# A change to a kernel

A Trainium2 kernel in Tile for eight cores. Each change is traced through the code before it is run; then its result is given, and at the end why.

## The inputs

From the reference program:

~~~python
kernel_name = 'mk_decoder_preln_d1_seqx_r8_41138e'
~~~

The reference program's inputs, by name, type and shape, before any split over the cores:

~~~text
x: bfloat16 [32, 64, 512]
ctx_1024: bfloat16 [32, 64, 128]
mask_SxS2_ff0: bfloat16 [64, 64]
L0_attn_in_proj_w: bfloat16 [18560, 512]
L0_attn_conv_w: bfloat16 [10240, 1, 4]
L0_attn_conv_b: bfloat16 [10240]
L0_attn_dt_bias: bfloat16 [128]
L0_attn_A_log: bfloat16 [128]
L0_attn_D: bfloat16 [128]
L0_attn_norm_w: bfloat16 [8192]
L0_attn_out_w: bfloat16 [512, 8192]
L0_ffn_A: bfloat16 [4, 16, 512]
L0_ffn_B: bfloat16 [4, 512, 16]
L0_ffn_Wr: bfloat16 [4, 512]
~~~

## The kernel

This version passes the check below.

~~~python
import concourse.bass as bass
from concourse import mybir
from concourse.masks import make_identity
AF = mybir.ActivationFunctionType
ALU = mybir.AluOpType
AX = mybir.AxisListType
BF = mybir.dt.bfloat16
F32 = mybir.dt.float32
CORES = ("core_a", "core_b", "hbm")
GROUPS = [list(range(8))]
EPS = 1e-5
def input_shard_spec():
    return {
        "x": (CORES, None, None),
        "ctx_1024": (CORES, None, None),
        "L0_attn_dt_bias": (CORES,),
        "L0_attn_A_log": (CORES,),
        "L0_attn_D": (CORES,),
        "L0_attn_norm_w": (CORES,),
        "L0_attn_out_w": (None, CORES),
    }
def kernel(tc, ins, outs):
    nc = tc.nc
    out = outs[0]
    x_in = ins["x"]
    w_in = ins["L0_attn_in_proj_w"]
    cw_in = ins["L0_attn_conv_w"]
    cb_in = ins["L0_attn_conv_b"]
    V, S, G, T = nc.vector, nc.scalar, nc.gpsimd, nc.tensor
    from contextlib import ExitStack
    with ExitStack() as es:
        cst = es.enter_context(tc.sbuf_pool(name="cst", bufs=1))
        wk = es.enter_context(tc.sbuf_pool(name="wk", bufs=2))
        prt = es.enter_context(tc.sbuf_pool(name="prt", bufs=1))
        raw_es = ExitStack()
        raw = raw_es.enter_context(tc.sbuf_pool(name="raw", bufs=1))
        pp = es.enter_context(tc.psum_pool(name="pp", bufs=2))
        def psA(shape, dt=F32, name="psA"):
            return pp.tile(shape, dt, tag="A", bufs=2, name=name)
        def psS(shape, dt=F32, name="psS"):
            return pp.tile(shape, dt, tag="S", bufs=2, name=name)
        x_raw = cst.tile([128, 2, 512], BF, name="x_raw")
        nc.sync.dma_start(out=x_raw[:], in_=x_in[:, :, :].rearrange("(q s) t c -> (s t) q c", q=2))
        pid = nc.sync.partition_id()
        w_raw = raw.tile([128, 18, 512], BF, name="w_raw")
        wdt_raw = raw.tile([16, 512], BF, name="wdt_raw")
        cw = cst.tile([128, 10, 4], BF, name="cw")
        cbBC = cst.tile([128, 2], BF, name="cbBC")
        ow_raw = raw.tile([128, 4, 1024], BF, name="ow_raw")
        nc.sync.dma_start(out=w_raw[:, 16, :], in_=w_in[bass.ds(pid * 128 + 16384, 128), :])
        nc.sync.dma_start(out=w_raw[:, 17, :], in_=w_in[bass.ds(pid * 128 + 17408, 128), :])
        wx = w_in[bass.ds(pid * 1024 + 8192, 1024), :].rearrange("(c p) h -> p c h", p=128)
        wz = w_in[bass.ds(pid * 1024, 1024), :].rearrange("(c p) h -> p c h", p=128)
        nc.sync.dma_start(out=w_raw[:, 8:12, :], in_=wx[:, 0:4, :])
        nc.sync.dma_start(out=wdt_raw[:], in_=w_in[bass.ds(pid * 16 + 18432, 16), :])
        nc.sync.dma_start(out=w_raw[:, 12:16, :], in_=wx[:, 4:8, :])
        nc.sync.dma_start(out=cw[:, 8, :], in_=cw_in[bass.ds(pid * 128 + 8192, 128), :, :].rearrange("p o k -> p (o k)"))
        nc.sync.dma_start(out=cw[:, 9, :], in_=cw_in[bass.ds(pid * 128 + 9216, 128), :, :].rearrange("p o k -> p (o k)"))
        nc.sync.dma_start(out=cw[:, 0:8, :], in_=cw_in[bass.ds(pid * 1024, 1024), :, :].rearrange("(c p) o k -> p c (o k)", p=128))
        nc.sync.dma_start(out=w_raw[:, 0:8, :], in_=wz)
        nc.sync.dma_start(out=cbBC[:, 0:1], in_=cb_in[bass.ds(pid * 128 + 8192, 128)].unsqueeze(1))
        nc.sync.dma_start(out=cbBC[:, 1:2], in_=cb_in[bass.ds(pid * 128 + 9216, 128)].unsqueeze(1))
        cbx = cst.tile([128, 8, 64], BF, name="cbx")
        V.memset(cbx[:], 0.0)
        for r in range(2):
            nc.sync.dma_start(out=cbx[64 * r:64 * r + 1, :, :],
                              in_=cb_in[bass.ds(pid * 1024, 1024)].rearrange("(c r d) -> r c d", r=2, d=64)[r:r + 1])
        nc.sync.dma_start(out=ow_raw[:], in_=ins["L0_attn_out_w"][:, :].rearrange("(c p) k -> p c k", p=128))
        dtb = cst.tile([128, 16], BF, name="dtb")
        alog = cst.tile([128, 16], BF, name="alog")
        dsk = cst.tile([128, 16], BF, name="dsk")
        for t_, nm in ((alog, "L0_attn_A_log"), (dtb, "L0_attn_dt_bias"), (dsk, "L0_attn_D")):
            S.dma_start(out=t_[:], in_=ins[nm][:].unsqueeze(0).broadcast_to([128, 16]))
        nw = cst.tile([128, 8], BF, name="nw")
        ctxr = cst.tile([128, 4, 128], BF, name="ctxr")
        msk = cst.tile([128, 64], BF, name="msk")
        fa = cst.tile([68, 512], BF, name="fa")
        fb = cst.tile([128, 4, 4, 16], BF, name="fb")
        nc.sync.dma_start(out=nw[:], in_=ins["L0_attn_norm_w"][:].rearrange("(c p) -> p c", p=128))
        for r in range(2):
            nc.sync.dma_start(out=ctxr[64 * r:64 * r + 64], in_=ins["ctx_1024"][:, :, :].rearrange("s t c -> t s c"))
        for r in range(2):
            nc.sync.dma_start(out=msk[64 * r:64 * r + 64], in_=ins["mask_SxS2_ff0"][:, :])
        nc.sync.dma_start(out=fa[0:64, :], in_=ins["L0_ffn_A"][:, :, :].rearrange("e r f -> (e r) f"))
        nc.sync.dma_start(out=fa[64:68, :], in_=ins["L0_ffn_Wr"][:, :])
        for e in range(4):
            nc.sync.dma_start(out=fb[:, :, e, :], in_=ins["L0_ffn_B"][e].rearrange("(c p) r -> p c r", p=128))
        ident = cst.tile([128, 128], BF, name="ident")
        make_identity(nc, ident[:])
        mhalf = cst.tile([128, 1], F32, name="mhalf")
        G.memset(mhalf[:], -0.5)
        trig = cst.tile([128, 128], BF, name="trig")
        G.memset(trig[:], 1.0)
        G.affine_select(out=trig[:], in_=trig[:], pattern=[[-1, 128]], compare_op=ALU.is_gt, fill=0.0, base=0, channel_multiplier=1)
        G.memset(trig[64:128, 0:64], 0.0)
        tri = cst.tile([128, 64], BF, name="tri")
        G.memset(tri[:], 1.0)
        for r in range(2):
            G.affine_select(out=tri[64 * r:64 * r + 64, :], in_=tri[64 * r:64 * r + 64, :], pattern=[[1, 64]],
                            compare_op=ALU.is_ge, fill=0.0, base=0, channel_multiplier=-1)
        onez = cst.tile([128, 64], BF, name="onez")
        G.memset(onez[:], 0.0)
        for r in range(2):
            G.memset(onez[64 * r:64 * r + 1, :], 1.0)
        XP, BP = [], []
        for b in range(1):
            t_ = cst.tile([128, 8, 8, 67], BF, name=f"xp{b}")
            G.memset(t_[:, :, :, 0:3], 0.0)
            XP.append(t_)
            t2 = cst.tile([128, 2, 8, 67], BF, name=f"bp{b}")
            G.memset(t2[:, :, :, 0:3], 0.0)
            BP.append(t2)
        es.enter_context(tc.manual_schedule(engines={mybir.EngineType.PE, mybir.EngineType.Activation, mybir.EngineType.DVE}))
        def ln_stats(src, n=128):
            st = wk.tile([n, 6], F32, tag="ln_st", name="ln_st")
            mv = wk.tile([n, 2], F32, tag="ln_mv", name="ln_mv")
            rs = wk.tile([n, 1], F32, tag="ln_rs", name="ln_rs")
            V.bn_stats(st[:], src)
            V.bn_aggr(mv[:], st[:])
            V.tensor_scalar(rs[:], mv[:, 1:2], EPS, None, op0=ALU.add)
            G.tensor_tensor(rs[:], rs[:], mhalf[0:n, :], op=ALU.pow)
            return mv, rs
        def ln_apply(src, dst, mv, rs):
            V.tensor_scalar(dst, src, mv[:, 0:1], rs[:, 0:1], op0=ALU.subtract, op1=ALU.mult)
        xn = raw.tile([128, 2, 512], BF, name="xn")
        snd = [raw.tile([128, 512], BF, name=f"snd{q}") for q in range(2)]
        xT = [cst.tile([128, 8, 4, 128], BF, name=f"xT{q}") for q in range(2)]
        lst = [ln_stats(x_raw[:, q, :]) for q in range(2)]
        for q in range(2):
            ln_apply(x_raw[:, q, :], xn[:, q, :], *lst[q])
            tp = psA([128, 4, 128], BF, name="tp")
            for k in range(4):
                T.transpose(tp[:, k, :], xn[:, q, 128 * k:128 * k + 128], ident[:])
            V.tensor_copy(snd[q][:], tp[:].rearrange("p k t -> p (k t)"))
            with tc.collective(replica_groups=GROUPS, shared_outs=[xT[q][:]], sems=1) as cc:
                inc = cc.remote_dma_broadcast_einops(
                    xT[q][:].rearrange("p r k t -> p r (k t)"), snd[q][:],
                    remote_sem=cc.sems[0], repeat="R p c -> S p R c")
                cc.wait_inc(cc.sems[0], inc, acquire=[xT[q][:]])
        I2 = cst.tile([128, 64], BF, name="I2")
        V.tensor_tensor(I2[:], ident[:, 0:64], ident[:, 64:128], op=ALU.add)
        I4 = cst.tile([128, 32], BF, name="I4")
        V.tensor_tensor(I4[:], I2[:, 0:32], I2[:, 32:64], op=ALU.add)
        Aneg = cst.tile([128, 16], F32, name="Aneg")
        S.activation(Aneg[:], alog[:], AF.Exp)
        V.tensor_scalar(Aneg[:], Aneg[:], -1.0, None, op0=ALU.mult)
        WT = cst.tile([128, 4, 18, 128], BF, name="WT")
        WdT = cst.tile([128, 4, 16], BF, name="WdT")
        npr = [0]
        def wprep(c):
            tp = pp.tile([128, 4, 128], BF, tag=("A", "E")[npr[0] // 2 % 2], bufs=2, name="tp")
            for k in range(4):
                T.transpose(tp[:, k, :], w_raw[:, c, 128 * k:128 * k + 128], ident[:])
            if npr[0] % 2:
                S.copy(WT[:, :, c, :], tp[:])
            else:
                V.tensor_copy(WT[:, :, c, :], tp[:])
            npr[0] += 1
        for c in (16, 17, 8, 9, 10, 11):
            wprep(c)
        tp = psS([128, 4, 16], BF, name="tpd")
        for k in range(4):
            T.transpose(tp[:, k, :], wdt_raw[:, 128 * k:128 * k + 128], ident[0:16, 0:16])
        V.tensor_copy(WdT[:], tp[:])
        for c in (12, 13, 14, 15):
            wprep(c)
        dts, dAs = [], []
        def dtcalc(pc):
            pd = psS([128, 8, 16], F32, name="pd")
            for t in range(8):
                for k in range(4):
                    T.matmul(pd[:, t, :], xT[pc][:, t, k, :], WdT[:, k, :], start=(k == 0), stop=(k == 3))
            v = wk.tile([128, 8, 16], F32, name="dtv", bufs=1)
            V.tensor_tensor(v[:], pd[:], dtb[:].unsqueeze(1).broadcast_to([128, 8, 16]), op=ALU.add)
            dt = cst.tile([128, 8, 16], F32, name=f"dt{pc}")
            av = wk.tile([128, 8, 16], F32, name="dtav", bufs=1)
            V.scalar_tensor_tensor(av[:], v[:], -1.0, v[:], op0=ALU.mult, op1=ALU.max)
            S.activation(av[:], av[:], AF.Exp, scale=-1.0)
            S.activation(av[:], av[:], AF.Ln, bias=1.0)
            V.scalar_tensor_tensor(dt[:], v[:], 0.0, av[:], op0=ALU.max, op1=ALU.add)
            dA = cst.tile([128, 8, 16], BF, name=f"dA{pc}")
            V.tensor_tensor(dA[:], dt[:], Aneg[:].unsqueeze(1).broadcast_to([128, 8, 16]), op=ALU.mult)
            dts.append(dt)
            dAs.append(dA)
        cwf = cst.tile([128, 2, 4], F32, name="cwf")
        V.tensor_copy(cwf[:], cw[:, 8:10, :])
        cbf = cst.tile([128, 2], F32, name="cbf")
        dgx = cst.tile([128, 4, 8, 64], BF, name="dgx")
        for k in range(4):
            G.tensor_tensor(dgx[:, k], I2[:].unsqueeze(1).broadcast_to([128, 8, 64]),
                            cw[:, 0:8, k].unsqueeze(2).broadcast_to([128, 8, 64]), op=ALU.mult)
        triE = cst.tile([128, 64, 16], BF, name="triE")
        V.tensor_copy(triE[:], tri[:].unsqueeze(2).broadcast_to([128, 64, 16]))
        DI = cst.tile([128, 16, 64], BF, name="DI")
        G.tensor_tensor(DI[:], I2[:].unsqueeze(1).broadcast_to([128, 16, 64]),
                        dsk[:].unsqueeze(2).broadcast_to([128, 16, 64]), op=ALU.mult)
        OWT = cst.tile([128, 8, 4, 128], BF, name="OWT")
        nwf = cst.tile([128, 8], F32, name="nwf")
        def owprep():
            V.tensor_copy(nwf[:], nw[:])
            for c in range(8):
                tp = psS([128, 4, 128], BF, name="tp")
                for k in range(4):
                    T.transpose(tp[:, k, :], ow_raw[:, k, 128 * c:128 * c + 128], ident[:])
                V.tensor_scalar(OWT[:, c], tp[:], nwf[:, c:c + 1], None, op0=ALU.mult)
                yield
        bd = cst.tile([128, 4], BF, name="bd")
        msk4d = cst.tile([128, 64], BF, name="msk4d")
        kT = raw.tile([128, 16, 64], BF, name="kT")
        Kb = cst.tile([128, 16, 4, 64], BF, name="Kb")
        Vb = cst.tile([128, 32, 2, 17], BF, name="Vb")
        fAT = cst.tile([128, 4, 68], BF, name="fAT")
        fBT = cst.tile([64, 4, 128], BF, name="fBT")
        crep = raw.tile([64, 32, 4, 16], BF, name="crep")
        def attn_consts():
            for r in range(2):
                G.memset(bd[64 * r:64 * r + 64, :], 1.0)
                G.affine_select(out=bd[64 * r:64 * r + 64, :], in_=bd[64 * r:64 * r + 64, :], pattern=[[-16, 4]], compare_op=ALU.is_ge, fill=0.0, base=0, channel_multiplier=1)
                G.affine_select(out=bd[64 * r:64 * r + 64, :], in_=bd[64 * r:64 * r + 64, :], pattern=[[16, 4]], compare_op=ALU.is_ge, fill=0.0, base=15, channel_multiplier=-1)
            G.tensor_copy(crep[:], ctxr[0:64].rearrange("p s (g d) -> p (s g) d", d=16).unsqueeze(2).broadcast_to([64, 32, 4, 16]))
            G.memset(Vb[:], 0.0)
            for r in range(2):
                G.tensor_copy(Vb[64 * r:64 * r + 64, :, r, 0:16], ctxr[64 * r:64 * r + 64].rearrange("p s (g d) -> p (s g) d", d=16))
                G.memset(Vb[64 * r:64 * r + 64, :, r, 16:17], 1.0)
            V.tensor_scalar(msk4d[:], msk[:], 4.0, None, op0=ALU.mult)
            yield
            crepf = crep[:].rearrange("p a b d -> p (a b d)")
            for s in range(4):
                tp = psS([128, 4, 64], F32, name="tpk")
                for ct in range(4):
                    o_ = (s * 4 + ct) * 128
                    T.matmul(tp[:, ct, :], crepf[:, o_:o_ + 128], ident[0:64, 0:64], start=True, stop=True)
                V.tensor_copy(kT[:, 4 * s:4 * s + 4, :], tp[:])
                G.tensor_tensor(Kb[:, 4 * s:4 * s + 4], kT[:, 4 * s:4 * s + 4, :].unsqueeze(2).broadcast_to([128, 4, 4, 64]),
                                bd[:].unsqueeze(1).unsqueeze(3).broadcast_to([128, 4, 4, 64]), op=ALU.mult)
                yield
            tp = psS([128, 4, 68], BF, name="tpf")
            for k in range(4):
                T.transpose(tp[:, k, :], fa[:, 128 * k:128 * k + 128], ident[0:68, 0:68])
            V.tensor_copy(fAT[:], tp[:])
            yield
            tp = psS([64, 4, 128], BF, name="tpf2")
            for k in range(4):
                T.transpose(tp[:, k, :], fb[:, k].rearrange("p e r -> p (e r)"), ident[:])
            V.tensor_copy(fBT[:], tp[:])
            yield
        part = [prt.tile([128, 8, 512], BF, name="part0"), None]
        ev = [None, None]
        class Q:
            pass
        def mkq(qi):
            q = Q()
            q.pc, q.hf = qi // 2, qi % 2
            q.xT = xT[q.pc][:, 4 * q.hf:4 * q.hf + 4]
            q.xp, q.bp = XP[0], BP[0]
            q.dt = dts[q.pc][:, 4 * q.hf:4 * q.hf + 4]
            q.dA = dAs[q.pc][:, 4 * q.hf:4 * q.hf + 4]
            q.bc = wk.tile([128, 2, 512], BF, name="bc")
            q.sz = wk.tile([128, 8, 512], BF, name="sz", bufs=1)
            q.xs = wk.tile([128, 4, 1024], BF, name="xs", bufs=1)
            q.L = [None] * 4
            q.xdt = [None] * 4
            q.py = [None] * 4
            q.g = [None] * 4
            return q
        def inproj(q, c):
            ps = psA([128, 512], F32, name="pin")
            for k in range(4):
                T.matmul(ps[:], WT[:, k, c, :], q.xT[:, :, k, :], start=(k == 0), stop=(k == 3))
            return ps
        def do_bc(q):
            for b in range(2):
                ps = inproj(q, 16 + b)
                S.copy(q.bp[:, b, :, 3:67], ps[:].rearrange("p (s t) -> p s t", t=64))
            q.ac = [wk.tile([128, 8, 64], F32, name="bcac", bufs=2) for _ in range(2)]
        def bcconv(q):
            for b in range(2):
                ac = q.ac[b]
                V.tensor_scalar(ac[:], q.bp[:, b, :, 0:64], cwf[:, b, 0:1], None, op0=ALU.mult)
                yield
                for k in range(1, 4):
                    V.scalar_tensor_tensor(ac[:], q.bp[:, b, :, k:k + 64], cwf[:, b, k:k + 1], ac[:], op0=ALU.mult, op1=ALU.add)
                    yield
        def do_bcsilu(q):
            for b in range(2):
                S.activation(q.bc[:, b, :], q.ac[b][:].rearrange("p s t -> p (s t)"), AF.Silu, bias=cbf[:, b:b + 1])
        def do_x(q, c):
            ps = inproj(q, 8 + c)
            S.copy(q.xp[:, c, :, 3:67], ps[:].rearrange("p (s t) -> p s t", t=64))
        def do_z(q, c):
            ps = inproj(q, c)
            S.activation(q.sz[:, c, :], ps[:], AF.Silu)
        def do_rh(q, t):
            rh = wk.tile([128, 64, 16], BF, name="rh")
            V.tensor_tensor(rh[:], triE[:], q.dA[:, t].unsqueeze(1).broadcast_to([128, 64, 16]), op=ALU.mult)
            return rh
        def do_e(q, t):
            rh = do_rh(q, t)
            L = wk.tile([128, 16, 64], BF, name="L", bufs=6)
            for e in range(2):
                pe = pp.tile([128, 32, 16], F32, tag=f"cv{e}", bufs=1, name="pe")
                T.matmul(pe[:], trig[:], rh[:, 32 * e:32 * e + 32, :], start=True, stop=True)
                S.activation(L[:, :, 32 * e:32 * e + 32], pe[:].rearrange("p i h -> p h i"), AF.Exp)
            q.L[t] = L
        def do_cb(q, t):
            pcb = psS([128, 64], F32, name="pcb")
            for s in range(2):
                o_ = t * 128 + s * 64
                T.matmul(pcb[64 * s:64 * s + 64, :], q.bc[:, 0, o_:o_ + 64], q.bc[:, 1, o_:o_ + 64], start=True, stop=True)
            cbm = wk.tile([128, 64], BF, name="cbm")
            V.tensor_tensor(cbm[:], pcb[:], tri[:], op=ALU.mult)
            L = q.L[t]
            V.tensor_tensor(L[:], L[:], cbm[:].unsqueeze(1).broadcast_to([128, 16, 64]), op=ALU.mult)
        def do_conv(q, t):
            pc_ = [pp.tile([128, 512], F32, tag=(f"cv{r}" if t % 2 == 0 else "E"), bufs=(1 if t % 2 == 0 else 2), name=f"cv{r}") for r in range(2)]
            for s in range(2):
                for r in range(2):
                    T.matmul(pc_[r][64 * s:64 * s + 64, :], onez[64 * r:64 * r + 64, :],
                             cbx[64 * r:64 * r + 64].rearrange("p c d -> p (c d)"), start=True, stop=False, skip_group_check=True)
            for c in range(8):
                for k in range(4):
                    for r in range(2):
                        for s in range(2):
                            T.matmul(pc_[r][64 * s:64 * s + 64, 64 * c:64 * c + 64],
                                     q.xp[64 * r:64 * r + 64, c, 2 * t + s, k:k + 64],
                                     dgx[64 * r:64 * r + 64, k, c, :], start=False, stop=(k == 3), skip_group_check=True)
            for r in range(2):
                S.activation(q.xs[:, t].rearrange("p (c r d) -> p r c d", r=2, d=64)[:, r],
                             pc_[r][:].rearrange("p (c d) -> p c d", d=64), AF.Silu)
            xdt = wk.tile([128, 16, 64], BF, name="xdt", bufs=5)
            V.tensor_tensor(xdt[:], q.xs[:, t].rearrange("p (h d) -> p h d", d=64),
                            q.dt[:, t].unsqueeze(2).broadcast_to([128, 16, 64]), op=ALU.mult)
            q.xdt[t] = xdt
        def do_y(q, t):
            py = [pp.tile([128, 8, 64], F32, tag="E", bufs=2, name="py") for s in range(2)]
            xdt, L = q.xdt[t], q.L[t]
            for c in range(8):
                for kind in range(2):
                    for s in range(2):
                        for r in range(2):
                            h = 2 * c + r
                            sl = slice(64 * s, 64 * s + 64)
                            if kind == 0:
                                T.matmul(py[s][64 * r:64 * r + 64, c, :], xdt[sl, h, :], L[sl, h, :], start=True, stop=False, skip_group_check=True)
                            else:
                                T.matmul(py[s][64 * r:64 * r + 64, c, :], q.xs[sl, t, 64 * h:64 * h + 64], DI[sl, h, :], start=False, stop=True, skip_group_check=True)
            g = wk.tile([128, 8, 128], BF, name="g")
            for s in range(2):
                o_ = t * 128 + s * 64
                V.tensor_tensor(g[:, :, 64 * s:64 * s + 64], py[s][:], q.sz[:, :, o_:o_ + 64], op=ALU.mult)
            q.g[t] = g
        def do_out(q, t):
            g = q.g[t]
            pg = psS([128, 32], F32, name="pg")
            po = psS([128, 512], F32, name="po")
            for c in range(8):
                for j in range(4):
                    T.matmul(pg[32 * j:32 * j + 32, :], g[:, c, 32 * j:32 * j + 32], g[:, c, 32 * j:32 * j + 32],
                             start=(c == 0), stop=(c == 7), tile_position=(0, 32 * j), skip_group_check=True)
            for c in range(8):
                T.matmul(po[:], g[:, c, :], OWT[:, c].rearrange("p k m -> p (k m)"), start=(c == 0), stop=(c == 7))
            dsc = wk.tile([128, 32], BF, name="dsc")
            ss = wk.tile([128, 1], F32, name="ss")
            V.scalar_tensor_tensor(dsc[:], pg[:], 1.0, I4[:], op0=ALU.mult, op1=ALU.mult, accum_out=ss[:])
            V.tensor_scalar(ss[:], ss[:], 1.0 / 1024, EPS, op0=ALU.mult, op1=ALU.add)
            G.tensor_tensor(ss[:], ss[:], mhalf[:], op=ALU.pow)
            S.activation(part[q.pc][:, 4 * q.hf + t, :], po[:], AF.Copy, scale=ss[:, 0:1])
        reds = [None, None]
        def rscat(pc):
            red = wk.tile([128, 512], BF, name="red", bufs=2)
            with tc.collective(replica_groups=GROUPS, shared_outs=[red[:]], shared_ins=[part[pc][:]], sems=1) as cc:
                inc = cc.remote_dma_broadcast_einops(red[:], part[pc][:], remote_sem=cc.sems[0],
                                                     reduce="R p S c -> S p c", op=ALU.add)
                cc.wait_inc(cc.sems[0], inc, acquire=[red[:]], acquire_for_writing=[part[pc][:]])
            reds[pc] = red
        def tail(pc):
            red = reds[pc]
            x1 = wk.tile([128, 512], F32, name="x1", bufs=1)
            V.tensor_tensor(x1[:], red[:], x_raw[:, pc, :], op=ALU.add)
            qn = wk.tile([128, 512], BF, name="qn", bufs=1)
            st = ln_stats(x1[:])
            ln_apply(x1[:], qn[:], *st)
            yield
            tq = psS([128, 4, 128], BF, name="tq")
            for k in range(4):
                T.transpose(tq[:, k, :], qn[:, 128 * k:128 * k + 128], ident[:])
            qT = wk.tile([128, 4, 128], BF, name="qT", bufs=1)
            V.tensor_copy(qT[:], tq[:])
            yield
            x2 = wk.tile([128, 512], F32, name="x2", bufs=1)
            prs = [None] * 4
            pv = [None]
            def av(ct):
                pr = prs[ct]
                tpp = psA([128, 4, 128], BF, name="tpp")
                for j in range(4):
                    T.transpose(tpp[:, j, :], pr[:, 128 * j:128 * j + 128], ident[:])
                pT = wk.tile([128, 4, 128], BF, name="pT")
                S.copy(pT[:], tpp[:])
                return pT
            def av2(ct, pT):
                if ct % 2 == 0:
                    pv[0] = psS([128, 16, 17], F32, name="pv")
                for j in range(4):
                    hp = (ct % 2) * 4 + j
                    gidx = 2 * ct + j // 2
                    for s in range(2):
                        T.matmul(pv[0][64 * s:64 * s + 64, 2 * hp:2 * hp + 2, :], pT[:, j, 64 * s:64 * s + 64],
                                 Vb[:, (2 * pc + s) * 8 + gidx], start=True, stop=True, skip_group_check=True)
                if ct % 2 == 1:
                    b = ct // 2
                    rc = wk.tile([128, 16], F32, name="rc")
                    V.reciprocal(rc[:], pv[0][:, :, 16])
                    ob = wk.tile([128, 16, 16], F32, name="ob", bufs=1)
                    V.tensor_tensor(ob[:], pv[0][:, :, 0:16], rc[:].unsqueeze(2).broadcast_to([128, 16, 16]), op=ALU.mult)
                    V.tensor_tensor(x2[:, 256 * b:256 * b + 256], ob[:].rearrange("p h d -> p (h d)"), x1[:, 256 * b:256 * b + 256], op=ALU.add)
            def sc(ct):
                ps = [pp.tile([128, 4, 64], F32, tag=f"cv{r}", bufs=1, name=f"sc{r}") for r in range(2)]
                for r in range(2):
                    for s in range(2):
                        sl = slice(64 * s, 64 * s + 64)
                        T.matmul(ps[r][sl], ident[64 * r:64 * r + 64, 64 * r:64 * r + 64], msk4d[64 * r:64 * r + 64, :].unsqueeze(1).broadcast_to([64, 4, 64]), start=True, stop=False, skip_group_check=True)
                for r in range(2):
                    for s in range(2):
                        sl = slice(64 * s, 64 * s + 64)
                        T.matmul(ps[r][sl], qT[64 * r:64 * r + 64, ct, sl], Kb[64 * r:64 * r + 64, (2 * pc + s) * 4 + ct], start=False, stop=True, skip_group_check=True)
                mx = wk.tile([128, 8], F32, name="mx")
                sb = wk.tile([128, 8, 64], F32, name="sb", bufs=2)
                for r in range(2):
                    V.tensor_reduce(mx[:, 4 * r:4 * r + 4], ps[r][:], axis=AX.X, op=ALU.max)
                    V.tensor_tensor(sb[:, 4 * r:4 * r + 4], ps[r][:], mx[:, 4 * r:4 * r + 4].unsqueeze(2).broadcast_to([128, 4, 64]), op=ALU.subtract)
                pr = wk.tile([128, 512], BF, name="pr")
                S.activation(pr[:], sb[:].rearrange("p h t -> p (h t)"), AF.Exp, scale=0.25)
                prs[ct] = pr
            sc(0)
            yield
            sc(1)
            yield
            pT0 = av(0)
            yield
            sc(2)
            av2(0, pT0)
            yield
            pT1 = av(1)
            yield
            sc(3)
            av2(1, pT1)
            yield
            pT2 = av(2)
            yield
            av2(2, pT2)
            pT3 = av(3)
            yield
            av2(3, pT3)
            fn = wk.tile([128, 512], BF, name="fn", tag="qn", bufs=1)
            st = ln_stats(x2[:])
            ln_apply(x2[:], fn[:], *st)
            yield
            tq = psS([128, 4, 128], BF, name="tq")
            for k in range(4):
                T.transpose(tq[:, k, :], fn[:, 128 * k:128 * k + 128], ident[:])
            fT = wk.tile([128, 4, 128], BF, name="fT", tag="qT", bufs=1)
            V.tensor_copy(fT[:], tq[:])
            yield
            pm = psS([128, 68], F32, name="pm")
            for k in range(4):
                T.matmul(pm[:], fT[:, k, :], fAT[:, k, :], start=(k == 0), stop=(k == 3))
            lg = wk.tile([128, 8], F32, name="lg")
            V.memset(lg[:], -1e30)
            V.tensor_copy(lg[:, 0:4], pm[:, 64:68])
            m8 = wk.tile([128, 8], F32, name="m8")
            V.max(m8[:], lg[:])
            hs = wk.tile([128, 1], F32, name="hs")
            V.tensor_scalar(hs[:], m8[:, 0:1], m8[:, 1:2], -0.5, op0=ALU.add, op1=ALU.mult)
            th = wk.tile([128, 4], F32, name="th")
            S.activation(th[:], lg[:, 0:4], AF.Tanh, bias=hs[:, 0:1])
            sel = wk.tile([128, 4], F32, name="sel")
            V.tensor_scalar(sel[:], lg[:, 0:4], m8[:, 1:2], 2.0, op0=ALU.is_ge, op1=ALU.mult)
            V.scalar_tensor_tensor(th[:], th[:], 1.0, sel[:], op0=ALU.add, op1=ALU.mult)
            mg = wk.tile([128, 4, 16], BF, name="mg")
            V.tensor_tensor(mg[:], pm[:, 0:64].rearrange("p (e r) -> p e r", r=16), th[:].unsqueeze(2).broadcast_to([128, 4, 16]), op=ALU.mult)
            yield
            tm = psS([64, 128], BF, name="tm")
            T.transpose(tm[:], mg[:].rearrange("p e r -> p (e r)"), ident[:])
            mT = wk.tile([64, 128], BF, name="mT")
            V.tensor_copy(mT[:], tm[:])
            yield
            pdl = psS([128, 512], F32, name="pdl")
            T.matmul(pdl[:], mT[:], fBT[:].rearrange("p k m -> p (k m)"), start=True, stop=True)
            x3 = wk.tile([128, 512], BF, name="x3", bufs=2)
            V.tensor_tensor(x3[:], pdl[:], x2[:], op=ALU.add)
            with tc.collective(replica_groups=GROUPS, shared_outs=[ev[pc][:]], sems=1) as cc:
                inc = cc.remote_dma_broadcast_einops(ev[pc][:], x3[:], remote_sem=cc.sems[0], repeat="R p c -> S p R c")
                cc.wait_inc(cc.sems[0], inc, acquire=[ev[pc][:]])
            o4 = out[:, :, :].rearrange("(r q s) t c -> q (s t) r c", q=2, s=2)
            nc.sync.dma_start(out=o4[pc], in_=ev[pc][:])
        def step(gen, n=1):
            for _ in range(n):
                if gen is not None:
                    next(gen, None)
        def X(q, fn=None, side=None):
            fn = list(fn or [])
            bg = None
            def f(n=1):
                for _ in range(n):
                    if fn:
                        fn.pop(0)()
            f()
            do_bc(q)
            bg = bcconv(q)
            f(2)
            for c in range(8):
                do_x(q, c)
                step(bg)
                step(side)
                if c % 2 == 1:
                    f(2)
                    do_e(q, c // 2)
            f(len(fn))
            step(bg, 9)
        def Z(q, side=None):
            do_bcsilu(q)
            for t in range(4):
                do_conv(q, t)
                do_z(q, 2 * t)
                step(side)
                do_cb(q, t)
                do_z(q, 2 * t + 1)
                step(side)
        def yo(q):
            Y, O = (lambda t: (lambda: do_y(q, t))), (lambda t: (lambda: do_out(q, t)))
            return [Y(0), Y(1), O(0), Y(2), O(1), Y(3), O(2), O(3)]
        dtcalc(0)
        q0 = mkq(0)
        def wz_gen():
            V.tensor_copy(cbf[:], cbBC[:])
            for c in range(8):
                wprep(c)
                yield
        X(q0, side=wz_gen())
        ow = owprep()
        Z(q0, side=ow)
        step(ow, 9)
        ac = attn_consts()
        dtcalc(1)
        q1 = mkq(1)
        X(q1, fn=yo(q0), side=ac)
        step(ac, 9)
        raw_es.close()
        late = es.enter_context(tc.sbuf_pool(name="late", bufs=1, reuse_waits="tile"))
        part[1] = late.tile([128, 8, 512], BF, name="part1")
        for i in range(2):
            ev[i] = late.tile([128, 8, 512], BF, name=f"ev{i}")
        Z(q1)
        q2 = mkq(2)
        X(q2, fn=yo(q1))
        rscat(0)
        Z(q2)
        q3 = mkq(3)
        tg = tail(0)
        step(tg, 2)
        X(q3, fn=yo(q2), side=tg)
        do_bcsilu(q3)
        do_conv(q3, 0)
        step(tg)
        for c in range(0, 3):
            do_z(q3, c)
        do_conv(q3, 1)
        step(tg)
        do_cb(q3, 0)
        for c in range(3, 6):
            do_z(q3, c)
        do_cb(q3, 1)
        do_conv(q3, 2)
        step(tg)
        do_z(q3, 6)
        do_z(q3, 7)
        step(tg)
        do_y(q3, 0)
        do_cb(q3, 2)
        do_conv(q3, 3)
        step(tg)
        do_y(q3, 1)
        do_out(q3, 0)
        do_cb(q3, 3)
        do_y(q3, 2)
        do_out(q3, 1)
        do_y(q3, 3)
        do_out(q3, 2)
        do_out(q3, 3)
        rscat(1)
        step(tg, 30)
        for _ in tail(1):
            pass
~~~

## The check

Each version is built for the chip and then run in the instruction-level simulator with its race detector on. The run must end, and the outputs must be finite and agree with the reference within bounds. A version can fail by a data race, a semaphore race, a deadlock, NaN or inf, wrong values, a read of memory that it has not written, or a refusal by the build. The simulator fills memory that was never written with NaN and refuses most reads of bytes that still belong to an earlier tile. Tile gives a tile its slot at its first write; tiles of one tag take their slots in the order in which the code first writes them, while other ready work may be reordered; a deadlock over slots is found when the kernel is built.

## Change 1, to the kernel above

~~~diff
--- before.py
+++ after.py
@@ -212,7 +212,12 @@
         fAT = cst.tile([128, 4, 68], BF, name="fAT")
         fBT = cst.tile([64, 4, 128], BF, name="fBT")
         crep = raw.tile([64, 32, 4, 16], BF, name="crep")
+        nident = cst.tile([128, 128], BF, name="nident")
+        ones = raw.tile([128, 128], BF, name="ones")
+        nsA = cst.tile([128, 68], F32, name="nsA")
         def attn_consts():
+            V.tensor_scalar(nident[:], ident[:], -1.0, None, op0=ALU.mult)
+            V.memset(ones[:], 1.0)
             for r in range(2):
                 G.memset(bd[64 * r:64 * r + 64, :], 1.0)
                 G.affine_select(out=bd[64 * r:64 * r + 64, :], in_=bd[64 * r:64 * r + 64, :], pattern=[[-16, 4]], compare_op=ALU.is_ge, fill=0.0, base=0, channel_multiplier=1)
@@ -242,7 +247,11 @@
             tp = psS([64, 4, 128], BF, name="tpf2")
             for k in range(4):
                 T.transpose(tp[:, k, :], fb[:, k].rearrange("p e r -> p (e r)"), ident[:])
-            V.tensor_copy(fBT[:], tp[:])
+            V.tensor_scalar(fBT[:], tp[:], 2.0, None, op0=ALU.mult)
+            tp = psS([128, 68], F32, name="tps")
+            for k in range(4):
+                T.matmul(tp[:], ones[:], fAT[:, k, :], start=(k == 0), stop=(k == 3))
+            V.tensor_scalar(nsA[:], tp[:], -1.0, None, op0=ALU.mult)
             yield
         part = [prt.tile([128, 8, 512], BF, name="part0"), None]
         ev = [None, None]
@@ -373,13 +382,18 @@
                                                      reduce="R p S c -> S p c", op=ALU.add)
                 cc.wait_inc(cc.sems[0], inc, acquire=[red[:]], acquire_for_writing=[part[pc][:]])
             reds[pc] = red
-        def tail(pc):
+        def tail(pc, last):
             red = reds[pc]
             x1 = wk.tile([128, 512], F32, name="x1", bufs=1)
             V.tensor_tensor(x1[:], red[:], x_raw[:, pc, :], op=ALU.add)
             qn = wk.tile([128, 512], BF, name="qn", bufs=1)
             st = ln_stats(x1[:])
             ln_apply(x1[:], qn[:], *st)
+            x2 = wk.tile([128, 512], F32, name="x2", bufs=1)
+            x2b = wk.tile([128, 512], BF, name="x2b", bufs=1)
+            st2 = wk.tile([128, 2, 6], F32, name="st2", bufs=1)
+            t72 = wk.tile([128, 72], F32, name="t72", bufs=1)
+            V.memset(t72[:, 68:72], -1e30)
             yield
             tq = psS([128, 4, 128], BF, name="tq")
             for k in range(4):
@@ -387,98 +401,101 @@
             qT = wk.tile([128, 4, 128], BF, name="qT", bufs=1)
             V.tensor_copy(qT[:], tq[:])
             yield
-            x2 = wk.tile([128, 512], F32, name="x2", bufs=1)
-            prs = [None] * 4
-            pv = [None]
-            def av(ct):
-                pr = prs[ct]
+            scp, prs, pTs, pv = [None] * 4, [None] * 4, [None] * 4, [None]
+            def sc(ct):
+                alt = last and ct % 2 == 1
+                ps = [pp.tile([128, 4, 64], F32, tag=("E" if alt else f"cv{r}"), bufs=(2 if alt else 1), name=f"sc{r}") for r in range(2)]
+                for r in range(2):
+                    T.matmul(ps[r][:], ident[:], msk4d[:].unsqueeze(1).broadcast_to([128, 4, 64]), start=True, stop=False, skip_group_check=True)
+                for s in range(2):
+                    for r in range(2):
+                        sl = slice(64 * s, 64 * s + 64)
+                        T.matmul(ps[r][sl], qT[64 * r:64 * r + 64, ct, sl], Kb[64 * r:64 * r + 64, (2 * pc + s) * 4 + ct], start=False, stop=not last, skip_group_check=True)
+                mx = wk.tile([128, 8], BF, name="mx")
+                for r in range(2):
+                    V.tensor_reduce(mx[:, 4 * r:4 * r + 4], ps[r][:], axis=AX.X, op=ALU.max)
+                if not last:
+                    sb = wk.tile([128, 8, 64], F32, name="sb", bufs=1)
+                    for r in range(2):
+                        V.tensor_tensor(sb[:, 4 * r:4 * r + 4], ps[r][:], mx[:, 4 * r:4 * r + 4].unsqueeze(2).broadcast_to([128, 4, 64]), op=ALU.subtract)
+                    pr = wk.tile([128, 512], BF, name="pr")
+                    S.activation(pr[:], sb[:].rearrange("p h t -> p (h t)"), AF.Exp, scale=0.25)
+                    prs[ct] = pr
+                scp[ct] = (ps, mx)
+            def sub(ct):
+                if not last:
+                    return
+                ps, mx = scp[ct]
+                pr = wk.tile([128, 512], BF, name="pr")
+                for r in range(2):
+                    T.matmul(ps[r][:], nident[:], mx[:, 4 * r:4 * r + 4].unsqueeze(2).broadcast_to([128, 4, 64]), start=False, stop=True, skip_group_check=True)
+                for r in range(2):
+                    S.activation(pr[:, 256 * r:256 * r + 256], ps[r][:].rearrange("p h t -> p (h t)"), AF.Exp, scale=0.25)
+                prs[ct] = pr
+            def tr(ct):
                 tpp = psA([128, 4, 128], BF, name="tpp")
                 for j in range(4):
-                    T.transpose(tpp[:, j, :], pr[:, 128 * j:128 * j + 128], ident[:])
+                    T.transpose(tpp[:, j, :], prs[ct][:, 128 * j:128 * j + 128], ident[:])
                 pT = wk.tile([128, 4, 128], BF, name="pT")
-                S.copy(pT[:], tpp[:])
-                return pT
-            def av2(ct, pT):
+                V.tensor_copy(pT[:], tpp[:])
+                pTs[ct] = pT
+            def av(ct):
                 if ct % 2 == 0:
                     pv[0] = psS([128, 16, 17], F32, name="pv")
                 for j in range(4):
                     hp = (ct % 2) * 4 + j
                     gidx = 2 * ct + j // 2
                     for s in range(2):
-                        T.matmul(pv[0][64 * s:64 * s + 64, 2 * hp:2 * hp + 2, :], pT[:, j, 64 * s:64 * s + 64],
+                        T.matmul(pv[0][64 * s:64 * s + 64, 2 * hp:2 * hp + 2, :], pTs[ct][:, j, 64 * s:64 * s + 64],
                                  Vb[:, (2 * pc + s) * 8 + gidx], start=True, stop=True, skip_group_check=True)
                 if ct % 2 == 1:
                     b = ct // 2
+                    hs_ = slice(256 * b, 256 * b + 256)
                     rc = wk.tile([128, 16], F32, name="rc")
                     V.reciprocal(rc[:], pv[0][:, :, 16])
                     ob = wk.tile([128, 16, 16], F32, name="ob", bufs=1)
                     V.tensor_tensor(ob[:], pv[0][:, :, 0:16], rc[:].unsqueeze(2).broadcast_to([128, 16, 16]), op=ALU.mult)
-                    V.tensor_tensor(x2[:, 256 * b:256 * b + 256], ob[:].rearrange("p h d -> p (h d)"), x1[:, 256 * b:256 * b + 256], op=ALU.add)
-            def sc(ct):
-                ps = [pp.tile([128, 4, 64], F32, tag=f"cv{r}", bufs=1, name=f"sc{r}") for r in range(2)]
-                for r in range(2):
-                    for s in range(2):
-                        sl = slice(64 * s, 64 * s + 64)
-                        T.matmul(ps[r][sl], ident[64 * r:64 * r + 64, 64 * r:64 * r + 64], msk4d[64 * r:64 * r + 64, :].unsqueeze(1).broadcast_to([64, 4, 64]), start=True, stop=False, skip_group_check=True)
-                for r in range(2):
-                    for s in range(2):
-                        sl = slice(64 * s, 64 * s + 64)
-                        T.matmul(ps[r][sl], qT[64 * r:64 * r + 64, ct, sl], Kb[64 * r:64 * r + 64, (2 * pc + s) * 4 + ct], start=False, stop=True, skip_group_check=True)
-                mx = wk.tile([128, 8], F32, name="mx")
-                sb = wk.tile([128, 8, 64], F32, name="sb", bufs=2)
-                for r in range(2):
-                    V.tensor_reduce(mx[:, 4 * r:4 * r + 4], ps[r][:], axis=AX.X, op=ALU.max)
-                    V.tensor_tensor(sb[:, 4 * r:4 * r + 4], ps[r][:], mx[:, 4 * r:4 * r + 4].unsqueeze(2).broadcast_to([128, 4, 64]), op=ALU.subtract)
-                pr = wk.tile([128, 512], BF, name="pr")
-                S.activation(pr[:], sb[:].rearrange("p h t -> p (h t)"), AF.Exp, scale=0.25)
-                prs[ct] = pr
-            sc(0)
-            yield
-            sc(1)
-            yield
-            pT0 = av(0)
-            yield
-            sc(2)
-            av2(0, pT0)
-            yield
-            pT1 = av(1)
-            yield
-            sc(3)
-            av2(1, pT1)
-            yield
-            pT2 = av(2)
-            yield
-            av2(2, pT2)
-            pT3 = av(3)
-            yield
-            av2(3, pT3)
-            fn = wk.tile([128, 512], BF, name="fn", tag="qn", bufs=1)
-            st = ln_stats(x2[:])
-            ln_apply(x2[:], fn[:], *st)
+                    V.tensor_tensor(x2[:, hs_], ob[:].rearrange("p h d -> p (h d)"), x1[:, hs_], op=ALU.add)
+                    S.copy(x2b[:, hs_], x2[:, hs_])
+                    V.bn_stats(st2[:, b, :], x2[:, hs_])
+            seq = ([[(sc, 0)], [(sc, 1)], [(sub, 0)], [(sub, 1)], [(tr, 0), (sc, 2)], [(tr, 1), (sc, 3)], [(av, 0), (sub, 2)],
+                    [(av, 1), (sub, 3)], [(tr, 2)], [(tr, 3), (av, 2)], [(av, 3)]] if last else
+                   [[(sc, 0)], [], [(sc, 1)], [(tr, 0)], [(sc, 2), (av, 0)], [(tr, 1)], [(sc, 3), (av, 1)], [(tr, 2)], [(tr, 3), (av, 2)], [(av, 3)]])
+            for i, st_ in enumerate(seq):
+                if i:
+                    yield
+                for f_, ct in st_:
+                    f_(ct)
+            mv = wk.tile([128, 2], F32, tag="ln_mv", name="mv2")
+            V.bn_aggr(mv[:], st2[:])
+            rs = wk.tile([128, 1], F32, tag="ln_rs", name="rs2")
+            V.tensor_scalar(rs[:], mv[:, 1:2], EPS, None, op0=ALU.add)
+            G.tensor_tensor(rs[:], rs[:], mhalf[:], op=ALU.pow)
             yield
             tq = psS([128, 4, 128], BF, name="tq")
             for k in range(4):
-                T.transpose(tq[:, k, :], fn[:, 128 * k:128 * k + 128], ident[:])
+                T.transpose(tq[:, k, :], x2b[:, 128 * k:128 * k + 128], ident[:])
             fT = wk.tile([128, 4, 128], BF, name="fT", tag="qT", bufs=1)
-            V.tensor_copy(fT[:], tq[:])
+            S.copy(fT[:], tq[:])
             yield
             pm = psS([128, 68], F32, name="pm")
             for k in range(4):
                 T.matmul(pm[:], fT[:, k, :], fAT[:, k, :], start=(k == 0), stop=(k == 3))
-            lg = wk.tile([128, 8], F32, name="lg")
-            V.memset(lg[:], -1e30)
-            V.tensor_copy(lg[:, 0:4], pm[:, 64:68])
+            hr = wk.tile([128, 1], F32, name="hr")
+            V.tensor_scalar(hr[:], rs[:], -0.5, None, op0=ALU.mult)
+            V.scalar_tensor_tensor(t72[:, 0:68], nsA[:], mv[:, 0:1], pm[:], op0=ALU.mult, op1=ALU.add)
+            lg = t72[:, 64:68]
             m8 = wk.tile([128, 8], F32, name="m8")
-            V.max(m8[:], lg[:])
+            V.max(m8[:], t72[:, 64:72])
             hs = wk.tile([128, 1], F32, name="hs")
-            V.tensor_scalar(hs[:], m8[:, 0:1], m8[:, 1:2], -0.5, op0=ALU.add, op1=ALU.mult)
+            V.tensor_scalar(hs[:], m8[:, 0:1], m8[:, 1:2], hr[:, 0:1], op0=ALU.add, op1=ALU.mult)
             th = wk.tile([128, 4], F32, name="th")
-            S.activation(th[:], lg[:, 0:4], AF.Tanh, bias=hs[:, 0:1])
+            S.activation(th[:], lg, AF.Tanh, bias=hs[:, 0:1], scale=rs[:, 0:1])
             sel = wk.tile([128, 4], F32, name="sel")
-            V.tensor_scalar(sel[:], lg[:, 0:4], m8[:, 1:2], 2.0, op0=ALU.is_ge, op1=ALU.mult)
+            V.tensor_scalar(sel[:], lg, m8[:, 1:2], rs[:, 0:1], op0=ALU.is_ge, op1=ALU.mult)
             V.scalar_tensor_tensor(th[:], th[:], 1.0, sel[:], op0=ALU.add, op1=ALU.mult)
             mg = wk.tile([128, 4, 16], BF, name="mg")
-            V.tensor_tensor(mg[:], pm[:, 0:64].rearrange("p (e r) -> p e r", r=16), th[:].unsqueeze(2).broadcast_to([128, 4, 16]), op=ALU.mult)
+            V.tensor_tensor(mg[:], t72[:, 0:64].rearrange("p (e r) -> p e r", r=16), th[:].unsqueeze(2).broadcast_to([128, 4, 16]), op=ALU.mult)
             yield
             tm = psS([64, 128], BF, name="tm")
             T.transpose(tm[:], mg[:].rearrange("p e r -> p (e r)"), ident[:])
@@ -557,9 +574,10 @@
         rscat(0)
         Z(q2)
         q3 = mkq(3)
-        tg = tail(0)
+        tg = tail(0, False)
         step(tg, 2)
         X(q3, fn=yo(q2), side=tg)
+        step(tg, 2)
         do_bcsilu(q3)
         do_conv(q3, 0)
         step(tg)
@@ -590,5 +608,6 @@
         do_out(q3, 3)
         rscat(1)
         step(tg, 30)
-        for _ in tail(1):
+        step(tg, 30)
+        for _ in tail(1, True):
             pass
~~~

### Trace

1. Hunks in order.
- Constants: `nident` and `nsA` in `cst`, `ones` in `raw`, with the writers of `nident` and `ones` at the head of `attn_consts`.
- `fBT` is now scaled by 2.0. A new `tps` tile (tag S) feeds `nsA`.
- `tail` gains `last`. `x2` moves up, and `x2b`, `st2` and `t72` are new (wk, bufs=1).
- `sc` is rewritten: full-height mask matmul, bf16 `mx`, and tag E for odd `ct` when `last`. `sub`, `tr` and `av` run from a `seq` list.
- The second layer norm is folded into the router (`mv`, `rs`, `hr`, `t72`).
- Call sites: `tail(0, False)`, an extra `step(tg, 2)`, a second `step(tg, 30)`, and `tail(1, True)`.

2. New constants. `V.tensor_scalar(nident[:], ident[:], -1.0...)` and `V.memset(ones[:], 1.0)` sit in the first segment of `attn_consts`. `attn_consts` has seven segments (1+4+1+1), and `X(q1, ..., side=ac)` gives eight steps. `ones` is therefore read in segment 7, before `raw_es.close()`. In `tps`, out[m,n] = sum over k of 1·fAT[k,n], summed over four chunks: the column sum on every partition. `fAT` comes from segment 6. `nsA` is [128,68] F32, fully written.

3. Space. With 32-byte rounding the changes are nident +256, nsA +288, ones +256, x2b +1024, st2 +64, t72 +288, hr +64, sb −2048 and lg −64: net +128 bytes. The earlier sum is cst 82848, raw 41984, wk 77696 and prt 8192, or 210720. The new sum is 210848, against about 208 KiB. It fits. `late` needs 24576, less than raw frees.

4. Do the segments of tail(0) still line up? `step(tg, 2)` runs the layer norm and `tq`. In `X(q3)`: c=0 sc0, c=1 empty, c=2 sc1, c=3 tr0, c=4 sc2+av0, c=5 tr1, c=6 sc3+av1, c=7 tr2. The new `step(tg, 2)` runs tr3+av2, then av3 with `bn_aggr`. The following steps do `tq`/`fT`, then the router, then `tm`, then `pdl` and the broadcast. The last falls after `do_z(q3, 7)`; later steps are no-ops. `ev[0]` was created after `raw_es.close()`, well before.

5. Can slots of tag S (bufs=2) lock? `pv` is first written at c=4 and last read by av1 at c=6. Between them, c=5 runs `f(2)`, which reaches O(3): Y0; Y1,O0; Y2,O1; Y3,O2; O3. `do_out` writes `pg` and then `po`, while `pv` holds one slot. `pg` takes the other. Its sole reader is `V.scalar_tensor_tensor(dsc[:], pg[:], ...)`, which does not depend on `po`, and nothing before it in DVE order depends on `po`. Once it has run, `pg`'s slot is free and `po` can take it without `pv`. Slots come from a free pool, so no cycle forms.

6. Tags cv0/cv1 in tail(0). `sc(1)` at c=2 comes after `do_e(q,0)` at c=1, whose readers are ACT Exps. The tile's last readers are the DVE subtracts in the same call. `do_e(q,1)` at c=3 waits only on those. `sb` with bufs=1: the subtract of sc1 waits on the Exp of sc0, earlier in ACT order. `pr` (2): sc2 needs tr0 done, at c=3; sc3 needs tr1 done, at c=5. `pT` (2): tr2 needs av0, earlier. No cycle.

7. tail(1), `last`. Order: sc0, sc1, sub0, sub1, tr0 sc2, tr1 sc3, av0 sub2, av1 sub3, tr2, tr3 av2, av3. cv banks: sc2 needs sub0's Exps, which come earlier. E banks: sc1 takes both; sc3 needs sub1's Exps, also earlier. `mx` (2): sc2's needs sub0's matmul. `pr` (2): sub2 needs tr0, sub3 needs tr1. `pT` (2): tr2 needs av0, tr3 needs av1. Every awaited reader precedes its waiter on PE, ACT and DVE. All E users of q3 come before `rscat(1)`.

8. PSUM bits in `sc`. `T.matmul(ps[r][:], ident[:], msk4d[:]..., start=True)` writes all 128 partitions and 256 columns of its own bank, so bits are cleared in four quadrants and then set. The score matmuls (`start=False`, 64-partition slices) accumulate. For `last`, `nident` with `start=False` adds −mx over the same columns, and no other start lies in that bank. The Trainium skill's PSUM page says a synchronised read inside an open group is allowed. `tensor_reduce` follows the score matmuls, and `sub` reads `mx`, so it follows the read.

9. Could different row tiles now collide in one bank? The mask matmul uses all 128 rows; the score matmul uses rows 64r to 64r+63. The skill's warning covers different row tiles of one tiling mode, which run on disjoint rows. A full-height matmul shares rows with either half, so the two are not disjoint tiles, and its TensorE page has matmuls start and end in program order. Within a bank the score matmuls that follow use only row tile 64r, for both s. No collision follows from this.

10. Softmax values. ident.T @ msk4d gives row p of `msk4d`, whose halves repeat, as before. `mx` rounds to bf16, but the same rounded value is subtracted from every element of a row, so the ratio is unchanged; −1·bf16 is exact in the matmul. Is a bf16 output of `tensor_reduce` refused as low-precision accumulation? Max selects and does not sum. The Trainium skill does not say, so a little doubt stays.

11. Router algebra. pm + nsA·mean = sum of (x2−mean)·A. Formerly `fn` carried rs; now the tanh takes `scale=rs`, `hs` = (m0+m1)·(−0.5·rs), `sel` = rs where selected, and `fBT` carries the 2. The product (1+tanh)·rs·2·centred equals the old (1+tanh)·2·normalised. rs>0 keeps the top two. `sel` compares `lg` with a maximum of the same fp32 numbers, so equality is exact.

12. Reads and operands. `V.max` reads t72[:,64:72]: 64:68 come from the fused op and 68:72 from the memset in segment 1. `st2[:, b, :]` is written for b=0 and 1 before `bn_aggr`, which merges two halves of 256. `x2b` is written in both halves. Only `pm` is a PSUM input of the fused op. Both pointer scalars in `hs` and in `sel` are F32. GpSimd's pow stays in SBUF. bf16 rounding of un-normalised `x2` is of the order that `fn` had.

13. Weighing. No slot cycle, unwritten byte or algebra slip was found. The riskiest new access is the DVE read of the open group followed by `T.matmul(ps[r][:], nident[:], mx...start=False`; `mx` itself orders it. What remains is a builder objection to bf16 `mx`, or router tolerance. The version is expected to pass.

Verdict before the run: it passes the check (chance of passing: 80 in 100).

### Result

The version passed the check.

## Why change 1 passed

A near version deadlocked:

~~~text
concourse.bass_interp.DeadlockException: Deadlock detected!
Tile py_3984 (needed by I-3986, InstMatmult from kernel.py::353) is waiting for a slot of tag 'E' of pool 'pp' (bufs=2); all of that tag's slots are held by sc0_3973, sc1_3974.
If the tiles on a line above must be live at the same time, raise bufs= for their tag or give some of them another tag.
Core 0, ins I-3987, InstMatmult from kernel.py::353 deadlocked waiting for instruction I-3986, InstMatmult from kernel.py::353 to start in instruction I-3987
Core 0, ins I-3988, InstMatmult from kernel.py::353 deadlocked waiting for instruction I-3987, InstMatmult from kernel.py::353 to start in instruction I-3988
[cut]
~~~

From that version to this one (the hunks that bear on the fault; one other is left out):

~~~diff
--- before.py
+++ after.py
@@ -383,5 +383,5 @@
                 cc.wait_inc(cc.sems[0], inc, acquire=[red[:]], acquire_for_writing=[part[pc][:]])
             reds[pc] = red
-        def tail(pc):
+        def tail(pc, last):
             red = reds[pc]
             x1 = wk.tile([128, 512], F32, name="x1", bufs=1)
@@ -404,6 +404,6 @@
             scp, prs, pTs, pv = [None] * 4, [None] * 4, [None] * 4, [None]
             def sc(ct):
-                tg_ = ("cv0", "cv1") if ct % 2 == 0 else ("E", "E")
-                ps = [pp.tile([128, 4, 64], F32, tag=tg_[r], bufs=1 + ct % 2, name=f"sc{r}") for r in range(2)]
+                alt = last and ct % 2 == 1
+                ps = [pp.tile([128, 4, 64], F32, tag=("E" if alt else f"cv{r}"), bufs=(2 if alt else 1), name=f"sc{r}") for r in range(2)]
                 for r in range(2):
                     T.matmul(ps[r][:], ident[:], msk4d[:].unsqueeze(1).broadcast_to([128, 4, 64]), start=True, stop=False, skip_group_check=True)
@@ -411,10 +411,19 @@
                     for r in range(2):
                         sl = slice(64 * s, 64 * s + 64)
-                        T.matmul(ps[r][sl], qT[64 * r:64 * r + 64, ct, sl], Kb[64 * r:64 * r + 64, (2 * pc + s) * 4 + ct], start=False, stop=False, skip_group_check=True)
+                        T.matmul(ps[r][sl], qT[64 * r:64 * r + 64, ct, sl], Kb[64 * r:64 * r + 64, (2 * pc + s) * 4 + ct], start=False, stop=not last, skip_group_check=True)
                 mx = wk.tile([128, 8], BF, name="mx")
                 for r in range(2):
                     V.tensor_reduce(mx[:, 4 * r:4 * r + 4], ps[r][:], axis=AX.X, op=ALU.max)
+                if not last:
+                    sb = wk.tile([128, 8, 64], F32, name="sb", bufs=1)
+                    for r in range(2):
+                        V.tensor_tensor(sb[:, 4 * r:4 * r + 4], ps[r][:], mx[:, 4 * r:4 * r + 4].unsqueeze(2).broadcast_to([128, 4, 64]), op=ALU.subtract)
+                    pr = wk.tile([128, 512], BF, name="pr")
+                    S.activation(pr[:], sb[:].rearrange("p h t -> p (h t)"), AF.Exp, scale=0.25)
+                    prs[ct] = pr
                 scp[ct] = (ps, mx)
             def sub(ct):
+                if not last:
+                    return
                 ps, mx = scp[ct]
                 pr = wk.tile([128, 512], BF, name="pr")
@@ -450,30 +459,12 @@
                     S.copy(x2b[:, hs_], x2[:, hs_])
                     V.bn_stats(st2[:, b, :], x2[:, hs_])
-            sc(0)
-            yield
-            sc(1)
-            yield
-            sub(0)
-            yield
-            sub(1)
-            yield
-            tr(0)
-            sc(2)
-            yield
-            tr(1)
-            sc(3)
-            yield
-            av(0)
-            sub(2)
-            yield
-            av(1)
-            sub(3)
-            yield
-            tr(2)
-            yield
-            tr(3)
-            av(2)
-            yield
-            av(3)
+            seq = ([[(sc, 0)], [(sc, 1)], [(sub, 0)], [(sub, 1)], [(tr, 0), (sc, 2)], [(tr, 1), (sc, 3)], [(av, 0), (sub, 2)],
+                    [(av, 1), (sub, 3)], [(tr, 2)], [(tr, 3), (av, 2)], [(av, 3)]] if last else
+                   [[(sc, 0)], [], [(sc, 1)], [(tr, 0)], [(sc, 2), (av, 0)], [(tr, 1)], [(sc, 3), (av, 1)], [(tr, 2)], [(tr, 3), (av, 2)], [(av, 3)]])
+            for i, st_ in enumerate(seq):
+                if i:
+                    yield
+                for f_, ct in st_:
+                    f_(ct)
             mv = wk.tile([128, 2], F32, tag="ln_mv", name="mv2")
             V.bn_aggr(mv[:], st2[:])
@@ -584,8 +575,8 @@
         Z(q2)
         q3 = mkq(3)
-        tg = tail(0)
+        tg = tail(0, False)
         step(tg, 2)
         X(q3, fn=yo(q2), side=tg)
-        step(tg, 3)
+        step(tg, 2)
         do_bcsilu(q3)
         do_conv(q3, 0)
~~~

The place most open to failure is tail(0), which runs as side work inside `X(q3, fn=yo(q2), side=tg)`, between the `do_y(q2, …)` calls that take both slots of tag E. The line that keeps it right is `alt = last and ct % 2 == 1`: with `last` False, `sc` never takes E, and its cv0/cv1 readers, the max and the subtract, sit in the same call.

In the near version odd `ct` always took E, and the release was the Exp in `sub(1)`, two side steps later. There c=0 runs `sc(0)`, c=1 runs `sc(1)`, then `f(2)` runs `do_y(q2, 2)`. Its `py` needs an E slot while `sub(1)` stands later in PE order, at c=3. The message says this: `py_3984` waits for tag 'E', held by `sc0_3973, sc1_3974`. The message names tiles, not calls; the code fixes the pair as `sc(1)` and `do_y(q2, 2)`, because `sc(3)`, the only other E user of tail(0), runs at c=5, where only O(3) is left, and no `do_y` follows before `sub(3)` at c=7.

The rule, from the code and the message: with the engine order fixed by `manual_schedule`, a tile's last reader must not stand behind, or depend on, the instruction waiting for its slot, unless another slot of the tag can come free without that instruction. In tail(1) the E slots are free of `do_y`, since all of q3's come before `rscat(1)`. The build's deadlock gave no program for a chip.

The trace in hindsight. Steps 6 and 7 decided it: they check slot release for tail(0) on cv and for tail(1) on E. No step says that tail(0) stays off E while `do_y(q2, …)` uses it, which is what the near version broke.

Step 3 is false: "raw 41984". The tiles sum to 18432+1024+8192+2048+2048+2048+4096 = 37888, so "210720" should be 206624 and "210848" should be 206752; the net +128 and the fit stand.

The pass settles step 10's doubt, that the build takes the bf16 `mx`, and the tolerance doubt of step 13. Step 9's reasoning on mixed-height matmuls in one bank remains untested on a chip; not run there.

To carry over. When side work interleaved with other code under a fixed engine order takes shared PSUM tags, check for each tag that a slot is free, or that the last reader of one of the held tiles neither stands behind nor depends on the instruction that asks for a slot.
